# A change to a kernel

A Trainium2 kernel in raw Bass. Each change is traced through the code before it is run; then its result is given, and at the end why.

## The inputs

From the reference program:

~~~python
kernel_name = 'mk_xattn_ffn_d1_seqx_r8_f685d3'
~~~

The reference program's inputs, by name, type and shape:

~~~text
x: float32 [4, 256, 256]
ctx_512: float32 [4, 256, 64]
L0_xattn_Wq: float32 [64, 64]
L0_xattn_Wk: float32 [64, 64]
L0_xattn_gamma_raw: float32 []
L0_ffn_gate_w: float32 [8, 256]
L0_ffn_w1: float32 [8, 128, 256]
L0_ffn_w2: float32 [8, 256, 128]
L0_ffn_w3: float32 [8, 128, 256]
L0_ffn_ws1: float32 [128, 256]
L0_ffn_ws2: float32 [256, 128]
L0_ffn_ws3: float32 [128, 256]
~~~

## The kernel

This version passes the check below. Parts that the changes do not touch are left out, as marked.

~~~python
import concourse.bass as bass
from concourse import mybir
from contextlib import ExitStack
F32 = mybir.dt.float32
F32R = mybir.dt.float32r
ALU = mybir.AluOpType
ACT = mybir.ActivationFunctionType
P = 128
B = 4
LAST = B - 1
N = 256
D = 256
DC = 64
HEADS = 4
T = N // P
KD = D // P
E = 8
INTER = 128
TOPK = int(N * 0.3)
SIM_SCALE = 1.0 / (float(DC // HEADS) ** 0.5 * HEADS)
LOWEST = -3.0e38
ROUNDS = (TOPK + 7) // 8
KTH = (TOPK - 1) % 8
WINDOW = 24
AIM = TOPK - WINDOW // 2 - 1
FIRST_PIVOT = 0.6
DENSITY = 118.0
FILL = 6
SLOTS = 1 + E // 2
def experts_of(slot):
    return [0] if slot == 0 else [2 * slot - 1, 2 * slot]
def attention_ffn(nc, x, ctxT, wqkT, gamma, gateT, w1t, w3t, w2t, ws1t, ws3t, ws2t, out):
    es = ExitStack()
    with es:
        def sb(name, shape, dt=F32):
            return es.enter_context(nc.sbuf_tensor(name, shape, dt))
        def pb(name):
            return es.enter_context(nc.psum_tensor(name, [P, 512], F32))
        def sem(name):
            return es.enter_context(nc.semaphore(name))
# ... lines 41 to 46 left out
        up_raw = sb("up_raw", [P, 1 + E, 2, KD, INTER])
        up_hi = sb("up_hi", [P, 1 + E, 2, KD, INTER], F32R)
        up_lo = sb("up_lo", [P, 1 + E, 2, KD, INTER], F32R)
# ... lines 50 to 57 left out
        ones = sb("ones", [P, 1])
        above = sb("above", [P, T, WINDOW])
# ... lines 60 to 63 left out
        qkT = [sb(f"qkT_{b}", [DC, 2, N]) for b in range(B)]
        scores = [sb(f"scores_{b}", [P, T, N]) for b in range(B)]
        left = sb("left", [P, T, N])
        top8 = sb("top8", [P, T, 8])
        st0 = [sb(f"st0_{b}", [P, T, 6]) for b in range(B)]
        mv0 = [sb(f"mv0_{b}", [P, T, 2]) for b in range(B)]
# ... lines 70 to 76 left out
        pivot = [sb(f"pivot_{b}", [P, T]) for b in range(B)]
        delta = [sb(f"delta_{b}", [P, T]) for b in range(B)]
        first_delta = sb("first_delta", [P, T])
        count = sb("count", [P, T])
        over = sb("over", [P, T, N])
        near = sb("near", [P, T, WINDOW])
        place = sb("place", [P, T, WINDOW])
        hit = sb("hit", [P, 1])
        hits = sb("hits", [1, 1], mybir.dt.int32)
        kth_pick = sb("kth_pick", [P, T, WINDOW])
        kth = sb("kth", [P, T])
        sig = [sb(f"sig_{b}", [P, T, N]) for b in range(B)]
        masked = sb("masked", [P, T, N])
# ... lines 90 to 128 left out
        ps_a = pb("ps_a")
        ps_b = pb("ps_b")
        ps_h = [pb("ps_h0"), pb("ps_h1")]
        ps_u = [pb("ps_u0"), pb("ps_u1")]
        ps_c = pb("ps_c")
        ps_y = pb("ps_y")
        ps_qk = [ps_h[0], ps_h[1], ps_u[0], ps_a]
        ps_sim = [ps_b, ps_y, ps_h[0], ps_h[1]]
        ctx0_in = sem("ctx0_in")
        ctx_in = sem("ctx_in")
        x_in = [sem(f"x_in{b}") for b in range(B)]
# ... lines 140 to 143 left out
        dve_self = sem("dve_self")
# ... lines 145 to 148 left out
        above_ready = sem("above_ready")
# ... lines 150 to 153 left out
        w_hi = sem("w_hi")
        up_lo0_ready = sem("up_lo0_ready")
        dn_lo0_ready = sem("dn_lo0_ready")
        up_lo_ready = sem("up_lo_ready")
        dn_lo_ready = sem("dn_lo_ready")
        qk_ready = sem("qk_ready")
        qk_copied = sem("qk_copied")
        sim_ready = sem("sim_ready")
        sim_copied = sem("sim_copied")
        tanh_ready = sem("tanh_ready")
        sig_ready = sem("sig_ready")
        stats0_ready = sem("stats0_ready")
# ... lines 166 to 168 left out
        hit_ready = sem("hit_ready")
        hits_ready = sem("hits_ready")
        hits_taken = sem("hits_taken")
        fallback = [sem(f"fallback{b}") for b in range(B)]
# ... lines 173 to 228 left out
        def _(pool):
            done = [0]
            def link(ins):
                done[0] += 1
                ins.then_inc(pool_self, 1)
                pool.wait_ge(pool_self, done[0])
            def lower_up(s):
                a, z_ = 2 * s - 1, 2 * s + 1
                pool.wait_ge(w_hi, 2 * s + 1)
                nc.gpsimd.tensor_tensor(up_lo[:, a:z_], up_raw[:, a:z_], up_hi[:, a:z_].bitcast(F32),
                                        ALU.subtract).then_inc(up_lo_ready, 1)
            def lower_down(s):
                a, z_ = 2 * s - 1, 2 * s + 1
                pool.wait_ge(w_hi, 2 * s + 2)
                nc.gpsimd.tensor_tensor(dn_lo[:, a:z_], dn_raw[:, a:z_], dn_hi[:, a:z_].bitcast(F32),
                                        ALU.subtract).then_inc(dn_lo_ready, 1)
            def norm1(b):
                pool.wait_ge(stats1_ready, b + 1)
                link(nc.gpsimd.tensor_scalar(var1[:, :], mv1[b][:, :, 1], 1e-5, None, ALU.add))
                link(nc.gpsimd.tensor_tensor(rs1[:, :], var1[:, :], minus_half[:, :], ALU.pow))
                if b == 0:
                    pool.wait_ge(gamma_ready, 1)
                link(nc.gpsimd.tensor_scalar(c1[:, :], rs1[:, :], g_rest[:, 0:1], None, ALU.mult))
                nc.gpsimd.tensor_scalar(sc1[:, :], c1[:, :], 1.0, None, ALU.add)
                link(nc.gpsimd.tensor_tensor(mc1[:, :], mv1[b][:, :, 0], c1[:, :], ALU.mult))
                link(nc.gpsimd.tensor_scalar(bi1[:, :], mc1[:, :], -1.0, None, ALU.mult))
                for t in range(T):
                    last = nc.gpsimd.tensor_scalar(ln1[:, t, :], x_sb[:, b, t, :], sc1[:, t:t + 1],
                                                   bi1[:, t:t + 1], ALU.mult, ALU.add)
                last.then_inc(norm1_done, 1)
            def deviation0():
                pool.wait_ge(stats0_ready, 1)
                link(nc.gpsimd.tensor_tensor(dev[0][:, :], mv0[0][:, :, 1], plus_half[:, :], ALU.pow))
                nc.gpsimd.tensor_scalar(step[0][:, :], dev[0][:, :], 1.0 / DENSITY, None, ALU.mult).then_inc(pivot0_ready, 1)
            def first_pivot(b):
                pool.wait_ge(stats0_ready, b + 1)
                link(nc.gpsimd.tensor_tensor(dev[b][:, :], mv0[b][:, :, 1], plus_half[:, :], ALU.pow))
                nc.gpsimd.tensor_scalar(step[b][:, :], dev[b][:, :], 0.5 / DENSITY, None, ALU.mult)
                link(nc.gpsimd.tensor_scalar(offset[b][:, :], dev[b][:, :], -FIRST_PIVOT, None, ALU.mult))
                nc.gpsimd.tensor_tensor(neg_pivot[b][:, :], offset[b][:, :], mv0[b][:, :, 0], ALU.subtract)\
                    .then_inc(pivot0_ready, 1)
            def second_pivot(b):
                pool.wait_ge(balance_ready, b)
                link(nc.gpsimd.tensor_scalar(excess[b][:, :], balance[b][:, :], float(N - 2 * AIM), None, ALU.add))
                link(nc.gpsimd.tensor_tensor(delta[b][:, :], excess[b][:, :], step[b][:, :], ALU.mult))
                nc.gpsimd.tensor_tensor(pivot[b][:, :], delta[b][:, :], neg_pivot[b][:, :], ALU.subtract)\
                    .then_inc(pivot_ready, 1)
            def sigmoid(b):
                pool.wait_ge(tanh_ready, b + 1)
                nc.gpsimd.tensor_scalar(sig[b][:, :, :], sig[b][:, :, :], g_quarter[:, 0:1], g_quarter[:, 0:1],
                                        ALU.mult, ALU.add).then_inc(sig_ready, 1)
# ... lines 280 to 284 left out
            def norm2(b):
                pool.wait_ge(stats2_ready, b + 1)
                link(nc.gpsimd.tensor_scalar(var2[:, :], mv2[:, :, 1], 1e-5, None, ALU.add))
                nc.gpsimd.tensor_tensor(rs2[:, :], var2[:, :], minus_half[:, :], ALU.pow).then_inc(rs2_ready, 1)
            def exps(b):
                pool.wait_ge(lgd_ready, b + 1)
                nc.gpsimd.tensor_tensor(ex[:, :, :], euler[:, :, :], lgd[:, :, :], ALU.pow).then_inc(exp_ready, 1)
            def low_g(b, s):
                i = SLOTS * b + s
                w = N * len(experts_of(s))
                pool.wait_ge(ghi_ready, i + 1)
                nc.gpsimd.tensor_tensor(g_lo[i % 3][:, :w], gc[i % 2][:, :w], g_hi[i % 3][:, :w].bitcast(F32),
                                        ALU.subtract).then_inc(glo_ready, 1)
# ... lines 298 to 317 left out
            deviation0()
            norm1(0)
            sigmoid(0)
            lower_up(1)
            lower_up(2)
            lower_up(3)
            lower_down(1)
            norm2(0)
            first_pivot(1)
            sigmoid(1)
            sigmoid(2)
            second_pivot(1)
            first_pivot(2)
            lower_up(4)
            first_pivot(3)
            exps(0)
            norm1(1)
            second_pivot(2)
            low_g(0, 0)
# ... lines 337 to 369 left out
        def _(act):
            act.dma_start(wqk_sb[:, :, :], wqkT).then_inc(ctx0_in, 16)
            nc.scalar.preload_act_table(ACT.Silu)
            act.dma_start(gamma_sb[:, :], gamma.partition_broadcast(P)).then_inc(gamma_in, 16)
            act.dma_start(gate_sb[:, :, :], gateT).then_inc(gate_in, 16)
            def upper_parts(s):
                ps = experts_of(s)
                a, z_ = ps[0], ps[-1] + 1
                act.wait_ge(w_in[s], 48)
                nc.scalar.activation(up_hi[:, a:z_], up_raw[:, a:z_], ACT.Copy).then_inc(w_hi, 1)
                nc.scalar.activation(dn_hi[:, a:z_], dn_raw[:, a:z_], ACT.Copy).then_inc(w_hi, 1)
            def copy_qk(b):
                act.wait_ge(qk_ready, b + 1)
                for a in range(2):
                    nc.scalar.activation(qkT[b][:, a, :], ps_qk[b][a * DC:(a + 1) * DC, 0:N], ACT.Copy)\
                        .then_inc(qk_copied, 1)
            def copy_scores(b):
                v = ps_sim[b][:, :].rearrange("p (t n) -> p t n", t=T)
                for t in range(T):
                    act.wait_ge(sim_ready, b + 1)
                    nc.scalar.activation(scores[b][:, t, :], v[:, t, :], ACT.Copy).then_inc(sim_copied, 1)
                nc.scalar.activation(sig[b][:, :, :], v, ACT.Tanh, scale=SIM_SCALE / 2).then_inc(tanh_ready, 1)
            def balance_scores(b):
                act.wait_ge(pivot0_ready, b + 1)
                if b >= 2:
                    act.wait_ge(balance_ready, b - 1)
                for t in range(T):
                    last = nc.scalar.activation(sides[t][:, :], scores[b][:, t, :], ACT.Sign,
                                                bias=neg_pivot[b][:, t:t + 1], accum_out=balance[b][:, t:t + 1])
                last.then_inc(balance_ready, 1)
            def high_z(b):
                act.wait_ge(zT_ready, b + 1)
                if b >= 2:
                    act.wait_ge(u_ready, SLOTS * (b - 1))
                nc.scalar.activation(z_hi[b % 2][:, :, :], ps_b[:, :].rearrange("p (k n) -> p k n", k=KD),
                                     ACT.Copy).then_inc(zhi_ready, 1)
# ... lines 406 to 430 left out
            def tanh_gamma():
                act.wait_ge(gamma_in, 16)
                nc.scalar.activation(g_tanh[:, :], gamma_sb[:, :], ACT.Tanh, scale=0.5).then_inc(gamma_tanh, 1)
            def upper_gate():
                act.wait_ge(gate_in, 16)
                nc.scalar.activation(gate_r[:, :, 0, :], gate_sb[:, :, :], ACT.Copy).then_inc(gate_hi, 1)
            def round_pick():
                act.wait_ge(pick_ready, 1)
                nc.scalar.activation(pick_r[:, :, :], pick[:, :, :], ACT.Copy).then_inc(pick_rounded, 1)
            def high_last(n):
                i, cols = SLOTS * B - 1, slice(n * N, (n + 1) * N)
                act.wait_ge(gc_last, n + 1)
                act.wait_ge(down_done, i - 2)
                nc.scalar.activation(g_hi[i % 3][:, cols], gc[i % 2][:, cols], ACT.Copy).then_inc(ghi_last, 1)
            tanh_gamma()
            copy_qk(0)
            copy_scores(0)
            upper_gate()
            upper_parts(0)
            copy_qk(1)
            upper_parts(1)
            copy_qk(2)
            copy_scores(1)
            round_pick()
            upper_parts(2)
            copy_scores(2)
            upper_parts(3)
            copy_qk(3)
            copy_scores(3)
            high_z(0)
            balance_scores(1)
            upper_parts(4)
# ... lines 463 to 505 left out
        def _(dve):
            done = [0]
            near_mark = [0] * T
            def link(ins):
                done[0] += 1
                ins.then_inc(dve_self, 1)
                dve.wait_ge(dve_self, done[0])
            def stats(src, st, mv, ready):
                for t in range(T):
                    last = nc.vector.bn_stats(st[:, t, :], src[:, t, :])
# ... lines 516 to 518 left out
                last.then_inc(ready, 1)
            def norm1(b):
                dve.wait_ge(x_in[b], 16)
                stats(x_sb[:, b], st1[b], mv1[b], stats1_ready)
            def score_stats(b):
                for t in range(T):
                    dve.wait_ge(sim_copied, T * b + t + 1)
                    last = nc.vector.bn_stats(st0[b][:, t, :], scores[b][:, t, :])
                link(last)
                for t in range(T):
                    last = nc.vector.bn_aggr(mv0[b][:, t, :], st0[b][:, t, :])
                last.then_inc(stats0_ready, 1)
            def pivots0():
                dve.wait_ge(pivot0_ready, 1)
                link(nc.vector.scalar_tensor_tensor(pivot[0][:, :], dev[0][:, :], FIRST_PIVOT, mv0[0][:, :, 0],
                                                    ALU.mult, ALU.add))
                for t in range(T):
                    last = nc.vector.tensor_scalar(over[:, t, :], scores[0][:, t, :], pivot[0][:, t:t + 1], 0.0,
                                                   ALU.is_gt, ALU.add, accum_out=count[:, t:t + 1])
                link(last)
                link(nc.vector.scalar_tensor_tensor(first_delta[:, :], count[:, :], float(AIM), step[0][:, :],
                                                    ALU.subtract, ALU.mult))
                nc.vector.tensor_tensor(pivot[0][:, :], pivot[0][:, :], first_delta[:, :], ALU.add).then_inc(pivot_ready, 1)
            def drop_above(b):
                dve.wait_ge(pivot_ready, b + 1)
                for t in range(T):
                    last = nc.vector.tensor_scalar(over[:, t, :], scores[b][:, t, :], pivot[b][:, t:t + 1], 0.0,
                                                   ALU.is_gt, ALU.add, accum_out=count[:, t:t + 1])
                link(last)
                link(nc.vector.scalar_tensor_tensor(left[:, :, :], over[:, :, :], LOWEST, scores[b][:, :, :],
                                                    ALU.mult, ALU.add))
            def take_near(b, r):
                for t in range(T):
                    if r > 0:
                        dve.wait_ge(dve_self, near_mark[t])
                        nc.vector.match_replace(out=left[:, t, :], in_to_replace=near[:, t, 8 * r - 8:8 * r],
                                                in_values=left[:, t, :], imm_value=LOWEST).then_inc(dve_self, 1)
                        done[0] += 1
                        near_mark[t] = done[0]
                for t in range(T):
                    if r > 0:
                        dve.wait_ge(dve_self, near_mark[t])
                    nc.vector.max(near[:, t, 8 * r:8 * r + 8], left[:, t, :]).then_inc(dve_self, 1)
                    done[0] += 1
                    near_mark[t] = done[0]
            def pick_kth(b):
                dve.wait_ge(dve_self, near_mark[T - 1])
                dve.wait_ge(above_ready, 1)
                link(nc.vector.tensor_tensor(place[:, :, :], above[:, :, :],
                                             count[:, :].unsqueeze(2).broadcast_to([P, T, WINDOW]), ALU.is_equal))
                if b >= 1:
                    dve.wait_ge(hits_ready, b)
                nc.vector.tensor_reduce(hit[:, :], place[:, :, :], axis=mybir.AxisListType.XY, op=ALU.add)\
                    .then_inc(hit_ready, 1)
                last = nc.vector.tensor_tensor(kth_pick[:, :, :], near[:, :, :], place[:, :, :], ALU.mult)
                link(last)
                link(nc.vector.tensor_reduce(kth[:, :], kth_pick[:, :, :], axis=mybir.AxisListType.X, op=ALU.add))
            def check_hits(b):
                dve.wait_ge(hits_ready, b + 1)
                nc.vector.tensor_copy(hits[:, :], ps_c[0:1, 0:1]).then_inc(hits_taken, 1)
                dve.wait_ge(hits_taken, b + 1)
                all_hits = dve.value_load(hits[0:1, 0:1], min_val=0, max_val=N)
                with dve.If(all_hits < N):
                    n = 0
                    for r in range(ROUNDS):
                        src = scores[b] if r == 0 else left
                        for t in range(T):
                            if r > 0:
                                dve.wait_ge(fallback[b], n - 1)
                            nc.vector.max(top8[:, t, :], src[:, t, :]).then_inc(fallback[b], 1)
                            n += 1
                        if r == ROUNDS - 1:
                            break
                        for t in range(T):
                            dve.wait_ge(fallback[b], n - 1)
                            nc.vector.match_replace(out=left[:, t, :], in_to_replace=top8[:, t, :],
                                                    in_values=src[:, t, :], imm_value=LOWEST)\
                                .then_inc(fallback[b], 1)
                            n += 1
                    dve.wait_ge(fallback[b], n)
                    nc.vector.tensor_copy(kth[:, :], top8[:, :, KTH]).then_inc(fallback[b], 1)
                    dve.wait_ge(fallback[b], n + 1)
            def mask(b):
                dve.wait_ge(sig_ready, b + 1)
                for t in range(T):
                    nc.vector.scalar_tensor_tensor(masked[:, t, :], scores[b][:, t, :], kth[:, t:t + 1],
                                                   sig[b][:, t, :], ALU.is_ge, ALU.mult).then_inc(masked_ready, 1)
            def add_masked0():
                dve.wait_ge(norm1_done, 1)
                dve.wait_ge(masked_ready, T)
                nc.vector.tensor_tensor(base[:, :, :], ln1[:, :, :], masked[:, :, :], ALU.add).then_inc(base_ready, 1)
            def lower_up0():
                dve.wait_ge(w_hi, 1)
                nc.vector.tensor_tensor(up_lo[:, 0], up_raw[:, 0], up_hi[:, 0].bitcast(F32),
                                        ALU.subtract).then_inc(up_lo0_ready, 1)
            def lower_down0():
                dve.wait_ge(w_hi, 2)
                nc.vector.tensor_tensor(dn_lo[:, 0], dn_raw[:, 0], dn_hi[:, 0].bitcast(F32),
                                        ALU.subtract).then_inc(dn_lo0_ready, 1)
            def residual1(b):
                dve.wait_ge(maskT_ready, b + 1)
# ... lines 620 to 622 left out
                nc.vector.tensor_tensor(x1[b % 2][:, :, :], base[:, :, :],
                                        ps_a[:, :].rearrange("p (t n) -> p t n", t=T), ALU.add).then_inc(x1_ready, 1)
                dve.wait_ge(x1_ready, b + 1)
                stats(x1[b % 2], st2, mv2, stats2_ready)
            def norm2(b):
                dve.wait_ge(rs2_ready, b + 1)
                dve.wait_ge(stats2_ready, b + 1)
                for t in range(T):
                    nc.vector.tensor_scalar(z[:, t, :], x1[b % 2][:, t, :], mv2[:, t, 0:1], rs2[:, t:t + 1],
                                            ALU.subtract, ALU.mult).then_inc(z_ready, 1)
# ... lines 633 to 636 left out
            def route_a(b):
                if b == 0:
                    dve.wait_ge(consts_ready, 1)
                dve.wait_ge(logits_ready, b + 1)
                link(nc.vector.tensor_copy(lgp[:, :, :, :],
                                           ps_a[:, 0:T * 2 * E].rearrange("p (t a e) -> p t a e", t=T, a=2)))
                link(nc.vector.tensor_tensor(lgx[:, :, 0:E], lgp[:, :, 0, :], lgp[:, :, 1, :], ALU.add))
                for t in range(T):
                    last = nc.vector.max(lg8[:, t, :], lgx[:, t, 0:E])
                link(last)
                nc.vector.tensor_copy(take[:, :, 0:2], lg8[:, :, 0:2]).then_inc(dve_self, 1)
                done[0] += 1
                if b >= 1:
                    dve.wait_ge(exp_ready, b)
                nc.vector.tensor_tensor(lgd[:, :, :], lgx[:, :, 0:E], lg8[:, :, 0:1].broadcast_to([P, T, E]),
                                        ALU.subtract).then_inc(lgd_ready, 1)
                dve.wait_ge(dve_self, done[0])
                for t in range(T):
                    last = nc.vector.match_replace(out=rest[:, t, :], in_to_replace=take[:, t, :],
                                                   in_values=lgx[:, t, :], imm_value=LOWEST)
                link(last)
                link(nc.vector.tensor_tensor(chosen[:, :, :], lgx[:, :, 0:E], rest[:, :, 0:E], ALU.not_equal))
            def route_b(b):
                dve.wait_ge(exp_ready, b + 1)
                nc.vector.tensor_reduce(exs[:, :], ex[:, :, :], axis=mybir.AxisListType.X, op=ALU.add)\
                    .then_inc(dve_self, 1)
                done[0] += 1
                nc.vector.tensor_tensor(exc[:, :, :], ex[:, :, :], chosen[:, :, :], ALU.mult)
                dve.wait_ge(dve_self, done[0])
                link(nc.vector.reciprocal(exr[:, :], exs[:, :]))
                link(nc.vector.tensor_tensor(comb[:, :, :], exc[:, :, :],
                                             exr[:, :].unsqueeze(2).broadcast_to([P, T, E]), ALU.mult))
                link(nc.vector.tensor_copy(comb_r[:, :, 0, :], comb[:, :, :]))
                nc.vector.tensor_tensor(comb_r[:, :, 1, :], comb[:, :, :], comb_r[:, :, 0, :].bitcast(F32),
                                        ALU.subtract).then_inc(comb_ready, 1)
            def gate_values(b, s):
                i = SLOTS * b + s
                w = N * len(experts_of(s))
                dve.wait_ge(silu_ready, i + 1)
                dve.wait_ge(u_ready, i + 1)
                if s == 0:
                    if i >= 2:
                        dve.wait_ge(glo_ready, i - 1)
                    nc.vector.tensor_tensor(gc[i % 2][:, :w], sil[i % 2][:, :w], ps_u[i % 2][:, :w],
                                            ALU.mult).then_inc(prod_ready, 1)
                else:
                    if 4 * b + s > 2:
                        dve.wait_ge(gc_ready, 4 * b + max(s - 2, 0))
                    nc.vector.tensor_tensor(prod[i % 2][:, :w], sil[i % 2][:, :w], ps_u[i % 2][:, :w],
                                            ALU.mult).then_inc(prod_ready, 1)
            def weigh_values(b, s):
                i = SLOTS * b + s
                if i >= 2:
                    dve.wait_ge(glo_ready, i - 1)
                dve.wait_ge(prod_ready, i + 1)
                dve.wait_ge(spread_ready, 4 * b + s)
                nc.vector.tensor_tensor(gc[i % 2][:, :], prod[i % 2][:, :], ps_c[:, :], ALU.mult).then_inc(gc_ready, 1)
# ... lines 694 to 706 left out
            def residual2(b):
                dve.wait_ge(down_done, SLOTS * (b + 1))
                nc.vector.tensor_tensor(fin[b][:, :, :], x1[b % 2][:, :, :],
                                        ps_y[:, :].rearrange("p (t d) -> p t d", t=T), ALU.add).then_inc(fin_ready, 1)
            def gamma_parts():
                dve.wait_ge(gamma_tanh, 1)
                nc.vector.tensor_scalar(g_rest[:, :], g_tanh[:, :], -0.5, 0.5, ALU.mult, ALU.add)
                nc.vector.tensor_scalar(g_quarter[:, :], g_tanh[:, :], 0.125, 0.125, ALU.mult, ALU.add)\
                    .then_inc(gamma_ready, 1)
            def lower_gate():
                dve.wait_ge(gate_hi, 1)
                nc.vector.tensor_tensor(gate_r[:, :, 1, :], gate_sb[:, :, :], gate_r[:, :, 0, :].bitcast(F32),
                                        ALU.subtract).then_inc(gate_ready, 1)
            gamma_parts()
            norm1(0)
            norm1(1)
            score_stats(0)
            lower_up0()
            pivots0()
            drop_above(0)
            take_near(0, 0)
            take_near(0, 1)
            take_near(0, 2)
            pick_kth(0)
            check_hits(0)
            mask(0)
            lower_gate()
            add_masked0()
# ... lines 735 to 742 left out
            route_a(0)
            gate_values(0, 0)
            take_near(1, 0)
            take_near(1, 1)
            gate_values(0, 1)
            take_near(1, 2)
            route_b(0)
            pick_kth(1)
            gate_values(0, 2)
            check_hits(1)
            mask(1)
            weigh_values(0, 1)
            weigh_values(0, 2)
            residual1(1)
# ... lines 757 to 764 left out
            gate_values(1, 0)
            for b in range(1, LAST):
                take_near(b + 1, 0)
                take_near(b + 1, 1)
                route_a(b)
                take_near(b + 1, 2)
                gate_values(b, 1)
                pick_kth(b + 1)
                route_b(b)
                check_hits(b + 1)
                mask(b + 1)
                residual2(b - 1)
                gate_values(b, 2)
                weigh_values(b, 1)
# ... lines 779 to 807 left out
        def _(pe):
            def keep_warm(n):
                pe.wait_ge(ident_ready, 2)
                for _ in range(n):
                    nc.tensor.matmul(ps_u[1][:, 0:P], ident[:, :], ident[:, :], start=True, stop=True)
            def project(b):
                if b == 0:
                    pe.wait_ge(ctx0_in, 32)
                else:
                    pe.wait_ge(ctx_in, 16)
                nc.tensor.matmul(ps_qk[b][:, 0:N], wqk_sb[:, :, :].rearrange("p a c -> p (a c)"),
                                 ctx_sb[:, b * N:(b + 1) * N], start=True, stop=True).then_inc(qk_ready, 1)
            def similar(b):
                pe.wait_ge(qk_copied, 2 * b + 2)
                for t in range(T):
                    last = nc.tensor.matmul(ps_sim[b][:, t * N:(t + 1) * N], qkT[b][:, 0, t * P:(t + 1) * P],
                                            qkT[b][:, 1, :], start=True, stop=True)
                last.then_inc(sim_ready, 1)
            def sum_hits(b):
                if b >= 2:
                    pe.wait_ge(gc_ready, 4 * (b - 1))
                pe.wait_ge(ident_ready, 2)
                pe.wait_ge(above_ready, 1)
                pe.wait_ge(hit_ready, b + 1)
                nc.tensor.matmul(ps_c[0:1, 0:1], ones[:, :], hit[:, :], start=True, stop=True).then_inc(hits_ready, 1)
            def transpose_masked(b):
                if b == 0:
                    pe.wait_ge(qk_copied, 2 * B)
                for t in range(T):
                    pe.wait_ge(masked_ready, T * b + t + 1)
                    for j in range(T):
                        last = nc.tensor.transpose(ps_a[:, j * N + t * P:j * N + (t + 1) * P],
                                                   masked[:, t, j * P:(j + 1) * P], ident[:, :])
                last.then_inc(maskT_ready, 1)
            def transpose_z(b):
                if b == 0:
                    pe.wait_ge(tanh_ready, 1)
                else:
                    pe.wait_ge(zlo_ready, b)
                for t in range(T):
                    pe.wait_ge(z_ready, T * b + t + 1)
                    for k in range(KD):
                        last = nc.tensor.transpose(ps_b[:, k * N + t * P:k * N + (t + 1) * P],
                                                   z[:, t, k * P:(k + 1) * P], ident[:, :])
                last.then_inc(zT_ready, 1)
            def logits(b):
                pe.wait_ge(zhi_ready, b + 1)
                if b == 0:
                    pe.wait_ge(gate_ready, 1)
                pe.wait_ge(zlo_ready, b + 1)
                pe.wait_ge(x1_ready, b + 1)
                n = 0
                for zz in (z_hi, z_lo):
                    for k in range(KD):
                        last = nc.tensor.matmul(ps_a[0:2 * E, 0:N], gate_r[:, k, :, :].rearrange("p a e -> p (a e)"),
                                                zz[b % 2][:, k, :], start=(n == 0), stop=(n == 2 * KD - 1))
                        n += 1
                last.then_inc(lgT_ready, 1)
            def transpose_logits(b):
                pe.wait_ge(lgT_copied, b + 1)
                for t in range(T):
                    last = nc.tensor.transpose(ps_a[:, t * 2 * E:(t + 1) * 2 * E], lgT[:, t * P:(t + 1) * P],
                                               ident[0:2 * E, 0:2 * E])
                last.then_inc(logits_ready, 1)
# ... lines 872 to 878 left out
            def up(b, s):
                i = SLOTS * b + s
                if s == 0:
                    pe.wait_ge(zhi_ready, b + 1)
                if i < 2:
                    pe.wait_ge(tanh_ready, i + 3)
                if b == 0:
                    pe.wait_ge(w_hi, 2 * s + 2)
                    if s == 0:
                        pe.wait_ge(up_lo0_ready, 1)
                    else:
                        pe.wait_ge(up_lo_ready, s)
                if i >= 2:
                    pe.wait_ge(silu_ready, i - 1)
                    pe.wait_ge(prod_ready, i - 1)
                for a, (bank, ready) in enumerate(((ps_h, h_ready), (ps_u, u_ready))):
                    for n, e in enumerate(experts_of(s)):
                        dst = bank[i % 2][:, n * N:(n + 1) * N]
                        m = 0
                        for w, zz in ((up_hi, z_hi), (up_lo, z_hi), (up_hi, z_lo)):
                            if zz is z_lo:
                                pe.wait_ge(zlo_ready, b + 1)
                            for k in range(KD):
                                last = nc.tensor.matmul(dst, w[:, e, a, k, :], zz[b % 2][:, k, :],
                                                        start=(m == 0), stop=(m == 3 * KD - 1))
                                m += 1
                    last.then_inc(ready, 1)
# ... lines 906 to 925 left out
            def down(b, s):
                i = SLOTS * b + s
                if s == 0 and b >= 1:
                    pe.wait_ge(fin_ready, b)
                if b == 0 and s == 0:
                    pe.wait_ge(tanh_ready, 2)
                    pe.wait_ge(dn_lo0_ready, 1)
                elif b == 0:
                    pe.wait_ge(dn_lo_ready, s)
                pe.wait_ge(ghi_ready, i + 1)
                pe.wait_ge(glo_ready, i + 1)
                for n, e in enumerate(experts_of(s)):
                    last = down_expert(i, s, n, e)
                last.then_inc(down_done, 1)
# ... lines 940 to 944 left out
                last.then_inc(down_done, 1)
            keep_warm(5)
            project(0)
            keep_warm(2)
            keep_warm(1)
            similar(0)
            project(1)
            project(2)
            keep_warm(2)
            project(3)
            similar(1)
            keep_warm(3)
            similar(2)
            keep_warm(2)
            keep_warm(2)
            keep_warm(7)
            sum_hits(0)
            keep_warm(3)
            transpose_masked(0)
            keep_warm(7)
            similar(3)
            transpose_z(0)
            keep_warm(2)
            logits(0)
            up(0, 0)
            transpose_logits(0)
            keep_warm(5)
            up(0, 1)
            up(0, 2)
            up(0, 3)
            sum_hits(1)
            transpose_comb(0)
            spread(0, 1)
            down(0, 0)
# ... lines 979 to 984 left out
            for b in range(1, LAST):
                spread(b - 1, 4)
                down(b - 1, 2)
                up(b, 0)
                logits(b)
                up(b, 1)
                transpose_logits(b)
                down(b - 1, 3)
                up(b, 2)
                down(b - 1, 4)
                sum_hits(b + 1)
                transpose_comb(b)
                up(b, 3)
                spread(b, 1)
# ... lines 999 to 1026 left out
def kernel(**inputs):
# ... lines 1028 to 1049 left out
    args = [nc.dram_tensor(k, v.shape, mybir.dt.from_np(v.dtype), kind="ExternalInput").ap()
            for k, v in arrays.items()]
    args.append(nc.dram_tensor("out_x", (B, N, D), F32, kind="ExternalOutput").ap())
# ... lines 1053 to 1056 left out
~~~

## The check

Each version is built for the chip and then run in the instruction-level simulator with its race detector on. The run must end, and the outputs must be finite and agree with the reference within bounds. A version can fail by a data race, a semaphore race, a deadlock, NaN or inf, wrong values, a read of memory that it has not written, or a refusal by the build. The simulator fills memory that was never written with NaN and refuses most reads of bytes that still belong to an earlier tile.

## Change 1, to the kernel above

~~~diff
--- before.py
+++ after.py
@@ -80,7 +80,8 @@
         count = sb("count", [P, T])
         over = sb("over", [P, T, N])
         near = sb("near", [P, T, WINDOW])
-        place = sb("place", [P, T, WINDOW])
+        not_over = sb("not_over", [P, T])
+        in_window = sb("in_window", [P, T])
         hit = sb("hit", [P, 1])
         hits = sb("hits", [1, 1], mybir.dt.int32)
         kth_pick = sb("kth_pick", [P, T, WINDOW])
@@ -133,7 +134,10 @@
         ps_c = pb("ps_c")
         ps_y = pb("ps_y")
         ps_qk = [ps_h[0], ps_h[1], ps_u[0], ps_a]
-        ps_sim = [ps_b, ps_y, ps_h[0], ps_h[1]]
+        ps_first = [ps_c, ps_y]
+        ps_sim = [None, ps_b, ps_h[0], ps_h[1]]
+        def hits_at(b):
+            return (ps_a if b == 0 else ps_c)[0:1, 0:1]
         ctx0_in = sem("ctx0_in")
         ctx_in = sem("ctx_in")
         x_in = [sem(f"x_in{b}") for b in range(B)]
@@ -158,6 +162,10 @@
         dn_lo_ready = sem("dn_lo_ready")
         qk_ready = sem("qk_ready")
         qk_copied = sem("qk_copied")
+        k0_copied = sem("k0_copied")
+        first_sim = sem("first_sim")
+        first_stats = sem("first_stats")
+        count_ready = sem("count_ready")
         sim_ready = sem("sim_ready")
         sim_copied = sem("sim_copied")
         tanh_ready = sem("tanh_ready")
@@ -242,6 +250,10 @@
                 pool.wait_ge(w_hi, 2 * s + 2)
                 nc.gpsimd.tensor_tensor(dn_lo[:, a:z_], dn_raw[:, a:z_], dn_hi[:, a:z_].bitcast(F32),
                                         ALU.subtract).then_inc(dn_lo_ready, 1)
+            def lower_up0():
+                pool.wait_ge(w_hi, 1)
+                nc.gpsimd.tensor_tensor(up_lo[:, 0], up_raw[:, 0], up_hi[:, 0].bitcast(F32),
+                                        ALU.subtract).then_inc(up_lo0_ready, 1)
             def norm1(b):
                 pool.wait_ge(stats1_ready, b + 1)
                 link(nc.gpsimd.tensor_scalar(var1[:, :], mv1[b][:, :, 1], 1e-5, None, ALU.add))
@@ -318,19 +330,20 @@
             deviation0()
             norm1(0)
             sigmoid(0)
+            lower_up0()
             lower_up(1)
-            lower_up(2)
-            lower_up(3)
-            lower_down(1)
             norm2(0)
             first_pivot(1)
+            lower_up(2)
+            second_pivot(1)
             sigmoid(1)
+            lower_up(3)
+            first_pivot(2)
+            lower_down(1)
+            exps(0)
+            lower_up(4)
             sigmoid(2)
-            second_pivot(1)
-            first_pivot(2)
-            lower_up(4)
             first_pivot(3)
-            exps(0)
             norm1(1)
             second_pivot(2)
             low_g(0, 0)
@@ -378,6 +391,14 @@
                 act.wait_ge(w_in[s], 48)
                 nc.scalar.activation(up_hi[:, a:z_], up_raw[:, a:z_], ACT.Copy).then_inc(w_hi, 1)
                 nc.scalar.activation(dn_hi[:, a:z_], dn_raw[:, a:z_], ACT.Copy).then_inc(w_hi, 1)
+            def copy_q0():
+                act.wait_ge(qk_ready, 1)
+                nc.scalar.activation(qkT[0][:, 0, :], ps_qk[0][0:DC, 0:N], ACT.Copy).then_inc(qk_copied, 1)
+            def tanh_first():
+                for t in range(T):
+                    act.wait_ge(first_stats, t + 1)
+                    last = nc.scalar.activation(sig[0][:, t, :], ps_first[t][:, 0:N], ACT.Tanh, scale=SIM_SCALE / 2)
+                last.then_inc(tanh_ready, 1)
             def copy_qk(b):
                 act.wait_ge(qk_ready, b + 1)
                 for a in range(2):
@@ -386,7 +407,7 @@
             def copy_scores(b):
                 v = ps_sim[b][:, :].rearrange("p (t n) -> p t n", t=T)
                 for t in range(T):
-                    act.wait_ge(sim_ready, b + 1)
+                    act.wait_ge(sim_ready, b)
                     nc.scalar.activation(scores[b][:, t, :], v[:, t, :], ACT.Copy).then_inc(sim_copied, 1)
                 nc.scalar.activation(sig[b][:, :, :], v, ACT.Tanh, scale=SIM_SCALE / 2).then_inc(tanh_ready, 1)
             def balance_scores(b):
@@ -442,21 +463,21 @@
                 act.wait_ge(gc_last, n + 1)
                 act.wait_ge(down_done, i - 2)
                 nc.scalar.activation(g_hi[i % 3][:, cols], gc[i % 2][:, cols], ACT.Copy).then_inc(ghi_last, 1)
+            copy_q0()
+            tanh_first()
             tanh_gamma()
-            copy_qk(0)
-            copy_scores(0)
+            copy_qk(1)
+            copy_qk(2)
+            upper_parts(0)
+            copy_qk(3)
+            copy_scores(1)
+            upper_parts(1)
             upper_gate()
-            upper_parts(0)
-            copy_qk(1)
-            upper_parts(1)
-            copy_qk(2)
-            copy_scores(1)
+            copy_scores(2)
+            upper_parts(2)
+            copy_scores(3)
             round_pick()
-            upper_parts(2)
-            copy_scores(2)
             upper_parts(3)
-            copy_qk(3)
-            copy_scores(3)
             high_z(0)
             balance_scores(1)
             upper_parts(4)
@@ -520,9 +541,20 @@
             def norm1(b):
                 dve.wait_ge(x_in[b], 16)
                 stats(x_sb[:, b], st1[b], mv1[b], stats1_ready)
+            def copy_k0():
+                dve.wait_ge(qk_ready, 1)
+                nc.vector.tensor_copy(qkT[0][:, 1, :], ps_qk[0][DC:2 * DC, 0:N]).then_inc(k0_copied, 1)
+            def first_score_stats():
+                for t in range(T):
+                    dve.wait_ge(first_sim, t + 1)
+                    nc.vector.bn_stats(st0[0][:, t, :], ps_first[t][:, 0:N]).then_inc(first_stats, 1)
+                dve.wait_ge(first_stats, T)
+                for t in range(T):
+                    last = nc.vector.bn_aggr(mv0[0][:, t, :], st0[0][:, t, :])
+                last.then_inc(stats0_ready, 1)
             def score_stats(b):
                 for t in range(T):
-                    dve.wait_ge(sim_copied, T * b + t + 1)
+                    dve.wait_ge(sim_copied, T * (b - 1) + t + 1)
                     last = nc.vector.bn_stats(st0[b][:, t, :], scores[b][:, t, :])
                 link(last)
                 for t in range(T):
@@ -532,21 +564,37 @@
                 dve.wait_ge(pivot0_ready, 1)
                 link(nc.vector.scalar_tensor_tensor(pivot[0][:, :], dev[0][:, :], FIRST_PIVOT, mv0[0][:, :, 0],
                                                     ALU.mult, ALU.add))
-                for t in range(T):
-                    last = nc.vector.tensor_scalar(over[:, t, :], scores[0][:, t, :], pivot[0][:, t:t + 1], 0.0,
+                dve.wait_ge(tanh_ready, 1)
+                for t in range(T):
+                    last = nc.vector.tensor_scalar(over[:, t, :], ps_first[t][:, 0:N], pivot[0][:, t:t + 1], 0.0,
                                                    ALU.is_gt, ALU.add, accum_out=count[:, t:t + 1])
                 link(last)
                 link(nc.vector.scalar_tensor_tensor(first_delta[:, :], count[:, :], float(AIM), step[0][:, :],
                                                     ALU.subtract, ALU.mult))
                 nc.vector.tensor_tensor(pivot[0][:, :], pivot[0][:, :], first_delta[:, :], ALU.add).then_inc(pivot_ready, 1)
+            def scores_of(b, t):
+                return ps_first[t][:, 0:N] if b == 0 else scores[b][:, t, :]
             def drop_above(b):
                 dve.wait_ge(pivot_ready, b + 1)
                 for t in range(T):
-                    last = nc.vector.tensor_scalar(over[:, t, :], scores[b][:, t, :], pivot[b][:, t:t + 1], 0.0,
-                                                   ALU.is_gt, ALU.add, accum_out=count[:, t:t + 1])
-                link(last)
-                link(nc.vector.scalar_tensor_tensor(left[:, :, :], over[:, :, :], LOWEST, scores[b][:, :, :],
-                                                    ALU.mult, ALU.add))
+                    nc.vector.tensor_scalar(over[:, t, :], scores_of(b, t), pivot[b][:, t:t + 1], 0.0,
+                                            ALU.is_gt, ALU.add, accum_out=count[:, t:t + 1]).then_inc(count_ready, 1)
+                dve.wait_ge(count_ready, T * (b + 1))
+                nc.vector.tensor_scalar(not_over[:, :], count[:, :], float(TOPK - 1), None, ALU.is_le)                    .then_inc(dve_self, 1)
+                done[0] += 1
+                mid_mark = done[0]
+                for t in range(T):
+                    nc.vector.scalar_tensor_tensor(left[:, t, :], over[:, t, :], LOWEST, scores_of(b, t),
+                                                   ALU.mult, ALU.add).then_inc(dve_self, 1)
+                    done[0] += 1
+                    near_mark[t] = done[0]
+                    if t == 0:
+                        dve.wait_ge(dve_self, mid_mark)
+                        if b >= 1:
+                            dve.wait_ge(hits_ready, b)
+                        nc.vector.scalar_tensor_tensor(in_window[:, :], count[:, :], float(TOPK - WINDOW),
+                                                       not_over[:, :], ALU.is_ge, ALU.mult,
+                                                       accum_out=hit[:, :]).then_inc(hit_ready, 1)
             def take_near(b, r):
                 for t in range(T):
                     if r > 0:
@@ -556,61 +604,58 @@
                         done[0] += 1
                         near_mark[t] = done[0]
                 for t in range(T):
-                    if r > 0:
-                        dve.wait_ge(dve_self, near_mark[t])
+                    dve.wait_ge(dve_self, near_mark[t])
                     nc.vector.max(near[:, t, 8 * r:8 * r + 8], left[:, t, :]).then_inc(dve_self, 1)
                     done[0] += 1
                     near_mark[t] = done[0]
             def pick_kth(b):
-                dve.wait_ge(dve_self, near_mark[T - 1])
-                dve.wait_ge(above_ready, 1)
-                link(nc.vector.tensor_tensor(place[:, :, :], above[:, :, :],
-                                             count[:, :].unsqueeze(2).broadcast_to([P, T, WINDOW]), ALU.is_equal))
-                if b >= 1:
-                    dve.wait_ge(hits_ready, b)
-                nc.vector.tensor_reduce(hit[:, :], place[:, :, :], axis=mybir.AxisListType.XY, op=ALU.add)\
-                    .then_inc(hit_ready, 1)
-                last = nc.vector.tensor_tensor(kth_pick[:, :, :], near[:, :, :], place[:, :, :], ALU.mult)
+                if b == 0:
+                    dve.wait_ge(above_ready, 1)
+                for t in range(T):
+                    dve.wait_ge(dve_self, near_mark[t])
+                    last = nc.vector.scalar_tensor_tensor(kth_pick[:, t, :], above[:, t, :], count[:, t:t + 1],
+                                                          near[:, t, :], ALU.is_equal, ALU.mult,
+                                                          accum_out=kth[:, t:t + 1])
                 link(last)
-                link(nc.vector.tensor_reduce(kth[:, :], kth_pick[:, :, :], axis=mybir.AxisListType.X, op=ALU.add))
+            def read_hits(b):
+                dve.wait_ge(hits_ready, b + 1)
+                nc.vector.tensor_copy(hits[:, :], hits_at(b)).then_inc(hits_taken, 1)
             def check_hits(b):
-                dve.wait_ge(hits_ready, b + 1)
-                nc.vector.tensor_copy(hits[:, :], ps_c[0:1, 0:1]).then_inc(hits_taken, 1)
                 dve.wait_ge(hits_taken, b + 1)
                 all_hits = dve.value_load(hits[0:1, 0:1], min_val=0, max_val=N)
                 with dve.If(all_hits < N):
                     n = 0
-                    for r in range(ROUNDS):
-                        src = scores[b] if r == 0 else left
+                    for t in range(T):
+                        dve.wait_ge(dve_self, near_mark[t])
+                        nc.vector.tensor_copy(left[:, t, :], scores_of(b, t)).then_inc(fallback[b], 1)
+                        n += 1
+                    for r in range(ROUNDS - 1):
                         for t in range(T):
-                            if r > 0:
-                                dve.wait_ge(fallback[b], n - 1)
-                            nc.vector.max(top8[:, t, :], src[:, t, :]).then_inc(fallback[b], 1)
+                            dve.wait_ge(fallback[b], n - 1)
+                            nc.vector.max(top8[:, t, :], left[:, t, :]).then_inc(fallback[b], 1)
                             n += 1
-                        if r == ROUNDS - 1:
-                            break
                         for t in range(T):
                             dve.wait_ge(fallback[b], n - 1)
                             nc.vector.match_replace(out=left[:, t, :], in_to_replace=top8[:, t, :],
-                                                    in_values=src[:, t, :], imm_value=LOWEST)\
+                                                    in_values=left[:, t, :], imm_value=LOWEST)\
                                 .then_inc(fallback[b], 1)
                             n += 1
+                    nc.vector.memset(count[:, :], float(8 * (ROUNDS - 1))).then_inc(fallback[b], 1)
+                    n += 1
                     dve.wait_ge(fallback[b], n)
-                    nc.vector.tensor_copy(kth[:, :], top8[:, :, KTH]).then_inc(fallback[b], 1)
-                    dve.wait_ge(fallback[b], n + 1)
+                    for t in range(T):
+                        nc.vector.max(near[:, t, 0:8], left[:, t, :]).then_inc(fallback[b], 1)
+                        n += 1
+                    dve.wait_ge(fallback[b], n)
             def mask(b):
                 dve.wait_ge(sig_ready, b + 1)
                 for t in range(T):
-                    nc.vector.scalar_tensor_tensor(masked[:, t, :], scores[b][:, t, :], kth[:, t:t + 1],
+                    nc.vector.scalar_tensor_tensor(masked[:, t, :], scores_of(b, t), kth[:, t:t + 1],
                                                    sig[b][:, t, :], ALU.is_ge, ALU.mult).then_inc(masked_ready, 1)
             def add_masked0():
                 dve.wait_ge(norm1_done, 1)
                 dve.wait_ge(masked_ready, T)
                 nc.vector.tensor_tensor(base[:, :, :], ln1[:, :, :], masked[:, :, :], ALU.add).then_inc(base_ready, 1)
-            def lower_up0():
-                dve.wait_ge(w_hi, 1)
-                nc.vector.tensor_tensor(up_lo[:, 0], up_raw[:, 0], up_hi[:, 0].bitcast(F32),
-                                        ALU.subtract).then_inc(up_lo0_ready, 1)
             def lower_down0():
                 dve.wait_ge(w_hi, 2)
                 nc.vector.tensor_tensor(dn_lo[:, 0], dn_raw[:, 0], dn_hi[:, 0].bitcast(F32),
@@ -717,18 +762,19 @@
                 dve.wait_ge(gate_hi, 1)
                 nc.vector.tensor_tensor(gate_r[:, :, 1, :], gate_sb[:, :, :], gate_r[:, :, 0, :].bitcast(F32),
                                         ALU.subtract).then_inc(gate_ready, 1)
+            copy_k0()
+            first_score_stats()
+            norm1(0)
             gamma_parts()
-            norm1(0)
-            norm1(1)
-            score_stats(0)
-            lower_up0()
             pivots0()
             drop_above(0)
             take_near(0, 0)
+            read_hits(0)
+            norm1(1)
+            check_hits(0)
             take_near(0, 1)
             take_near(0, 2)
             pick_kth(0)
-            check_hits(0)
             mask(0)
             lower_gate()
             add_masked0()
@@ -743,13 +789,14 @@
             route_a(0)
             gate_values(0, 0)
             take_near(1, 0)
+            read_hits(1)
+            gate_values(0, 1)
+            check_hits(1)
             take_near(1, 1)
-            gate_values(0, 1)
+            route_b(0)
             take_near(1, 2)
-            route_b(0)
+            gate_values(0, 2)
             pick_kth(1)
-            gate_values(0, 2)
-            check_hits(1)
             mask(1)
             weigh_values(0, 1)
             weigh_values(0, 2)
@@ -765,13 +812,14 @@
             gate_values(1, 0)
             for b in range(1, LAST):
                 take_near(b + 1, 0)
+                read_hits(b + 1)
+                route_a(b)
+                check_hits(b + 1)
                 take_near(b + 1, 1)
-                route_a(b)
+                gate_values(b, 1)
                 take_near(b + 1, 2)
-                gate_values(b, 1)
                 pick_kth(b + 1)
                 route_b(b)
-                check_hits(b + 1)
                 mask(b + 1)
                 residual2(b - 1)
                 gate_values(b, 2)
@@ -817,22 +865,30 @@
                     pe.wait_ge(ctx_in, 16)
                 nc.tensor.matmul(ps_qk[b][:, 0:N], wqk_sb[:, :, :].rearrange("p a c -> p (a c)"),
                                  ctx_sb[:, b * N:(b + 1) * N], start=True, stop=True).then_inc(qk_ready, 1)
+            def similar0():
+                pe.wait_ge(qk_copied, 1)
+                pe.wait_ge(k0_copied, 1)
+                for t in range(T):
+                    nc.tensor.matmul(ps_first[t][:, 0:N], qkT[0][:, 0, t * P:(t + 1) * P], qkT[0][:, 1, :],
+                                     start=True, stop=True).then_inc(first_sim, 1)
             def similar(b):
-                pe.wait_ge(qk_copied, 2 * b + 2)
+                pe.wait_ge(qk_copied, 2 * b + 1)
                 for t in range(T):
                     last = nc.tensor.matmul(ps_sim[b][:, t * N:(t + 1) * N], qkT[b][:, 0, t * P:(t + 1) * P],
                                             qkT[b][:, 1, :], start=True, stop=True)
                 last.then_inc(sim_ready, 1)
             def sum_hits(b):
+                if b == 0:
+                    pe.wait_ge(qk_copied, 2 * B - 1)
                 if b >= 2:
                     pe.wait_ge(gc_ready, 4 * (b - 1))
                 pe.wait_ge(ident_ready, 2)
                 pe.wait_ge(above_ready, 1)
                 pe.wait_ge(hit_ready, b + 1)
-                nc.tensor.matmul(ps_c[0:1, 0:1], ones[:, :], hit[:, :], start=True, stop=True).then_inc(hits_ready, 1)
+                nc.tensor.matmul(hits_at(b), ones[:, :], hit[:, :], start=True, stop=True).then_inc(hits_ready, 1)
             def transpose_masked(b):
                 if b == 0:
-                    pe.wait_ge(qk_copied, 2 * B)
+                    pe.wait_ge(hits_taken, 1)
                 for t in range(T):
                     pe.wait_ge(masked_ready, T * b + t + 1)
                     for j in range(T):
@@ -841,7 +897,7 @@
                 last.then_inc(maskT_ready, 1)
             def transpose_z(b):
                 if b == 0:
-                    pe.wait_ge(tanh_ready, 1)
+                    pe.wait_ge(tanh_ready, 2)
                 else:
                     pe.wait_ge(zlo_ready, b)
                 for t in range(T):
@@ -945,28 +1001,23 @@
                 last.then_inc(down_done, 1)
             keep_warm(5)
             project(0)
-            keep_warm(2)
             keep_warm(1)
-            similar(0)
+            similar0()
             project(1)
             project(2)
-            keep_warm(2)
             project(3)
             similar(1)
             keep_warm(3)
             similar(2)
-            keep_warm(2)
-            keep_warm(2)
-            keep_warm(7)
             sum_hits(0)
-            keep_warm(3)
+            similar(3)
+            keep_warm(18)
             transpose_masked(0)
-            keep_warm(7)
-            similar(3)
+            keep_warm(10)
             transpose_z(0)
             keep_warm(2)
+            up(0, 0)
             logits(0)
-            up(0, 0)
             transpose_logits(0)
             keep_warm(5)
             up(0, 1)
~~~

### Trace

1. The diff, hunk by hunk.
- Buffers: `place` goes; `not_over` and `in_window`, [P, T] each, arrive.
- Banks: `ps_first = [ps_c, ps_y]`; `ps_sim = [None, ps_b, ps_h0, ps_h1]`; `hits_at(0)` is in `ps_a`, `hits_at(1..3)` in `ps_c`.
- Semaphores: `k0_copied`, `first_sim`, `first_stats`, `count_ready`.
- Pool: gains `lower_up0`; its call order changes.
- Scalar: `copy_q0`, `tanh_first`; `copy_scores` waits `sim_ready` b; order changes.
- Vector helpers: `copy_k0`, `first_score_stats`, `scores_of`, a rewritten `drop_above`, `pick_kth`, fallback and `mask`; `check_hits` is split into `read_hits` and `check_hits`.
- Vector order: `read_hits(b)` and `check_hits(b)` come right after, or soon after, `take_near(b, 0)`.
- PE: `similar0`, changed waits in `similar`, `sum_hits`, `transpose_masked`, `transpose_z`; `sum_hits(0)` and `similar(3)` move up, `up(0, 0)` goes before `logits(0)`.

2. Do the shifted counts agree? `qk_copied` gets 1 from `copy_q0`, then 2 per batch: 3, 5, 7. `similar(b)` waits `2 * b + 1`, so 3, 5, 7. `sum_hits(0)` waits `2 * B - 1` = 7. `sim_ready` is 1, 2, 3 for b = 1, 2, 3, matching `act.wait_ge(sim_ready, b)`. `score_stats(1)` waits `sim_copied` 1 and 2. These agree.

3. Are the reused banks free? `similar(2)` overwrites `ps_h0`, which held projection 0; `copy_q0` is covered by `qk_copied`, `copy_k0` by `pe.wait_ge(k0_copied, 1)` in `similar0`. `similar(3)` overwrites `ps_h1` after `qk_copied` 7. `transpose_z(0)` overwrites `ps_b` after `tanh_ready` 2, the tanh of batch 1. `up(0, 0)` waits `tanh_ready` 3, which frees `ps_h0`; `up(0, 1)` waits 4, which frees `ps_h1`. `transpose_masked(0)` overwrites `ps_a` after `hits_taken` 1. Closed.

4. Can two engines meet in one bank? `copy_q0` reads partitions 0-63 of `ps_h0` while `copy_k0` reads 64-127; the Trainium skill's PSUM page says different quadrants of one bank do not collide. `tanh_first` reads `ps_first[t]` after `first_stats` t + 1, and the next Vector read, in `pivots0`, follows `dve.wait_ge(tanh_ready, 1)`. `down(0, 0)` writes `ps_y` only after values derived from `masked` have passed through PE, so `mask(0)` has read it. Closed.

5. Are the new operands legal? In `drop_above`, `left` takes `over` from SBUF and `scores_of(0, t)` from PSUM; in `mask`, only the scores are in PSUM. Each instruction has at most one PSUM tensor input. Whether `accum_out` of `scalar_tensor_tensor` sums, as `kth` and `hit` need, the Trainium skill does not say; this stays open.

6. Is the fallback consistent? TOPK is 76, ROUNDS 10, KTH 3. Nine rounds remove 72 values, `count` becomes 72, and the slot picked is 75 - 72 = 3 if `above` counts down from TOPK - 1 as the old check implies (its fill is left out). The window 52..75 fits `in_window`. Its waits run 2 copies, then max at n - 1 and replacement at n - 1, so each t waits for its own predecessor. `hit` is overwritten only after `hits_ready` b. Closed.

7. Does `drop_above` order its own chain? Two `count_ready` increments per batch meet `T * (b + 1)`; `in_window` waits `mid_mark` for `not_over`; `take_near(b, 0)` waits `near_mark[t]` for `left`. Closed.

8. Does the moved Pool order stall? `second_pivot(1)` waits `balance_ready` 1. Scalar reaches `balance_scores(1)` after `high_z(0)`, which needs `rs2_ready` 1 from Pool's `norm2(0)`, earlier in Pool's list. `lower_up(2)` and `lower_up(3)` wait `w_hi` 5 and 7, both before `high_z(0)` on Scalar. No cycle there.

9. Can `read_hits(0)` be met? It waits `hits_ready` 1. PE's `sum_hits(0)` follows `similar(2)` and needs `hit_ready` 1 from `drop_above(0)`, already issued on Vector. Yes.

10. Can `read_hits(1)` be met? Vector now runs `route_a(0)`, `gate_values(0, 0)`, `take_near(1, 0)`, `read_hits(1)`, `gate_values(0, 1)`. The read begins with `dve.wait_ge(hits_ready, b + 1)`, so it needs 2. Only `sum_hits` increments `hits_ready`; after `sum_hits(0)` it is 1, and the second increment needs `sum_hits(1)`.

11. Where does PE run `sum_hits(1)`? The last hunk ends at the context line `up(0, 1)`; the following lines are unchanged: `up(0, 2)`, `up(0, 3)`, `sum_hits(1)`. In `up`, `i = SLOTS * b + s` and `if i >= 2` there is `pe.wait_ge(prod_ready, i - 1)`.
- `up(0, 2)`: i = 2, needs `prod_ready` 1, given by `gate_values(0, 0)`. It passes.
- `up(0, 3)`: i = 3, needs `prod_ready` 2.

12. Who raises `prod_ready` to 2? `gate_values` increments it once per call, in either branch. The second call is `gate_values(0, 1)`, which now stands behind `read_hits(1)` in Vector's instruction stream. Hence Vector holds at `hits_ready` 2, PE holds at `prod_ready` 2 in front of `sum_hits(1)`, and neither can move. Each engine's sequencer takes its waits in program order, so nothing behind them can overtake. In the old order `gate_values(0, 1)` preceded `pick_kth(1)` and `check_hits(1)`, so `prod_ready` reached 2 first.

13. Could an omitted line break the cycle? The Vector lines left out end before `route_a(0)`, and the printed lines from there to `gate_values(0, 1)` are consecutive. On PE, `up(0, 1)` through `sum_hits(1)` are consecutive. `weigh_last` and `silu` are partly left out, but no call to either is printed between the two Vector waits. The cycle rests on printed lines alone.

14. The loop, briefly: for b = 1, `read_hits(2)` precedes `gate_values(1, 1)`, while PE's `sum_hits(2)` follows `up(1, 2)`, i = 7, needing `prod_ready` 6, which `gate_values(1, 0)` supplies. The loop does not repeat this cycle.

15. Weighing: the bank reuse and count changes hold, and the `accum_out` meaning is open. The cycle of `read_hits(1)` → `sum_hits(1)` → `up(0, 3)` → `gate_values(0, 1)` → `read_hits(1)` is met on every schedule and before any output of the run is complete. The forecast is a deadlock.

Verdict before the run: it deadlocks (chance of passing: 3 in 100).

### Result

The version deadlocked.

~~~text
DeadlockException: Deadlock detected!
simulate(): machine quiescent with 55 timeline(s) still parked — deadlock:
  core 0 I-1654: parked on SemWait { wait: SyncWait { sync_type: semaphore, id: 173, ant_name: Some("prod_ready"), wait_mode: sem_ge_imm, wait_value: Some(2), wait_reg: None }, receive_overhead_ns: 29 }
  core 0 I-1674: parked on Devic
~~~

## Trying a fix

Steps 10 to 12 found it: the parked wait on `prod_ready` for 2, I-1654, matches `up(0, 3)`; the message is cut at I-1674. Issuing `sum_hits(1)` before `up(0, 3)`, as the loop does, keeps Vector's early read. Step 14 clears the same slip there.

~~~diff
--- before.py
+++ after.py
@@ -1023,6 +1023,6 @@
             up(0, 1)
             up(0, 2)
+            sum_hits(1)
             up(0, 3)
-            sum_hits(1)
             transpose_comb(0)
             spread(0, 1)
~~~

`sum_hits(1)` now needs only `hit_ready` 2, raised by `drop_above(1)` before `take_near(1, 0)`. Vector then reads, runs `gate_values(0, 1)` and frees `up(0, 3)`. Bank `ps_c` stays safe: `transpose_masked(0)` waited for `mask(0)`, and `spread(0, 1)` still follows. The main risk is a second stall hidden behind this one, likely in Pool's left-out order around `exps(1)`, or the `accum_out` meaning. Chance of passing: 77 in 100.

The patched version passed the check.

The run confirms that the new PE order ends the stall with right outputs in the simulator; the patched version was not run on a chip. It cures the fault and keeps every Vector move, but `up(0, 3)` can no longer start before the hit sum. Putting `gate_values(0, 1)` ahead of `read_hits(1)` would also break the cycle in the printed lines, untested. That `drop_above(1)` precedes rests on a left-out call; "needs only `hit_ready` 2" omits waits that `sum_hits(0)` already met.

## Why change 1 failed

The deciding rule comes from the code: a wait placed ahead of the instruction that feeds the other engine holds that instruction back. In the first kernel `gate_values(0, 1)` preceded `check_hits(1)`, which protected the same PE order. The Trainium skill's page on debugging hangs lists unsatisfiable semaphore waits as a cause, so a chip would hang too (not run).

The trace in hindsight. Steps 10 to 12 decided it, and their counts hold.

Step 14 recounts on the printed lines: `up(1, 2)` has `i` = 7 and needs 6. It also depends on left-out loop lines and on Scalar's order; the failing run stopped too early to test it, and the patched version passed with the loop unchanged.

Step 6 took the fill of `above` as a condition, and the passing run need not have entered the fallback. Step 13 calls `weigh_last` and `silu` partly left out, but the printed code shows neither a definition nor a call of them; its cycle does not need them. Step 5's doubt about `accum_out` could not be settled by the deadlock; the patched version keeps those instructions and its outputs agree, which speaks for summing in `kth`, in the simulator only. It says less of `hit`: one that came out too small could have sent the run into the fallback and left the outputs right.

To carry over. When a change moves a wait earlier in one engine's stream, find the instruction that satisfies it, list its waits and every wait ahead of it on its own engine, and check that none is fed, directly or through another engine, by an instruction now standing behind the moved wait.
